# Startup of the Q projection: head loads split into halves with their own semaphores, moved K-block boundaries, one bank order for the first block, GpSimd constants moved to the front

A Trainium2 kernel in raw Bass for eight cores, reviewed for correctness before it was run.

## The reference

~~~python
import numpy as np
import jax
import jax.numpy as jnp
def _softmax(x, axis=-1):
    return jax.nn.softmax(x, axis=axis)
def _gelu(x):
    return jax.nn.gelu(x, approximate=True)
def _silu(x):
    return jax.nn.silu(x)
def _sigmoid(x):
    return jax.nn.sigmoid(x)
def _layernorm(x, axis=-1, eps=1e-5):
    m = jnp.mean(x, axis=axis, keepdims=True)
    v = jnp.var(x, axis=axis, keepdims=True)
    return (x - m) / jnp.sqrt(v + eps)
def _scatter_add(tgt, idx, src, axis=0):
    return tgt.at[idx].add(src)
def _segment_sum(src, seg, n):
    return jax.ops.segment_sum(src, seg, n)
kernel_name = 'mk_seq_postln_d1_jaxref_2048_572356'
def setup_inputs(seed: int = 0):
    np.random.seed(seed)
    _w = jnp.asarray
    def _L0_attn_setup():
        import jax, jax.numpy as jnp
        import numpy as np
        D_MODEL = 2048
        NHEAD = 16
        LN_EPS = 1e-05
        key = jax.random.key(seed)
        ks = jax.random.split(key, 6)
        scale = 1.0 / np.sqrt(D_MODEL)
        return {'x': jax.random.normal(ks[0], (4, 4096, D_MODEL), dtype=jnp.float32), 'Wq': jax.random.normal(ks[1], (D_MODEL, D_MODEL), dtype=jnp.float32) * scale, 'Wv': jax.random.normal(ks[2], (D_MODEL, D_MODEL), dtype=jnp.float32) * scale, 'Wg': jax.random.normal(ks[3], (D_MODEL, D_MODEL), dtype=jnp.float32) * scale, 'Wo': jax.random.normal(ks[4], (D_MODEL, D_MODEL), dtype=jnp.float32) * scale, 'beta': jnp.full((NHEAD,), -0.2, dtype=jnp.float32), 'ln_g': jnp.ones((D_MODEL,), dtype=jnp.float32), 'ln_b': jnp.zeros((D_MODEL,), dtype=jnp.float32)}
    _L0_attn_in = _L0_attn_setup()
    def _L0_ffn_setup():
        import jax, jax.numpy as jnp
        import numpy as np
        HIDDEN = 2048
        INTER = 8192
        BATCH, LOCAL_SEQ = (2, 4096)
        key = jax.random.key(seed)
        k1, k2, k3 = jax.random.split(key, 3)
        h_shard = jax.random.normal(k1, (BATCH, LOCAL_SEQ, HIDDEN), dtype=jnp.float32)
        w_gate_up = jax.random.normal(k2, (2 * INTER, HIDDEN), dtype=jnp.float32) * 0.02
        w_down = jax.random.normal(k3, (HIDDEN, INTER), dtype=jnp.float32) * 0.02
        return {'h_shard': h_shard, 'w_gate_up': w_gate_up, 'w_down': w_down}
    _L0_ffn_in = _L0_ffn_setup()
    _d = {
        "L0_attn_x": _L0_attn_in["x"],
        "L0_attn_Wq": _L0_attn_in["Wq"],
        "L0_attn_Wv": _L0_attn_in["Wv"],
        "L0_attn_Wg": _L0_attn_in["Wg"],
        "L0_attn_Wo": _L0_attn_in["Wo"],
        "L0_attn_beta": _L0_attn_in["beta"],
        "L0_attn_ln_g": _L0_attn_in["ln_g"],
        "L0_attn_ln_b": _L0_attn_in["ln_b"],
        "L0_ffn_w_gate_up": _L0_ffn_in["w_gate_up"],
        "L0_ffn_w_down": _L0_ffn_in["w_down"],
    }
    _x0 = _d["L0_attn_x"]
    _d["L0_attn_x"] = jax.random.normal(jax.random.fold_in(jax.random.key(seed), 1), (4, 2048, 2048), dtype=_x0.dtype)
    del _x0
    return _d
def reference(L0_attn_x, L0_attn_Wq, L0_attn_Wv, L0_attn_Wg, L0_attn_Wo, L0_attn_beta, L0_attn_ln_g, L0_attn_ln_b, L0_ffn_w_gate_up, L0_ffn_w_down):
    def _L0_attn_ref(x, Wq, Wv, Wg, Wo, beta, ln_g, ln_b):
        import jax, jax.numpy as jnp
        import numpy as np
        D_MODEL = 2048
        NHEAD = 16
        LN_EPS = 1e-05
        B, S, D = x.shape
        H = NHEAD
        Dh = D // H
        q = (x @ Wq).reshape(B, S, H, Dh)
        v = (x @ Wv).reshape(B, S, H, Dh)
        lam = jax.nn.sigmoid(beta)[None, :, None]
        v_t = jnp.moveaxis(v, 1, 0)
        def step(prev, vt):
            new = lam * prev + vt
            return (new, new)
        _, rest = jax.lax.scan(step, v_t[0], v_t[1:])
        states = jnp.concatenate([v_t[:1], rest], axis=0)
        states = jnp.moveaxis(states, 0, 1)
        y = (q * states).reshape(B, S, D)
        mu = jnp.mean(y, axis=-1, keepdims=True)
        var = jnp.var(y, axis=-1, keepdims=True)
        y = (y - mu) * jax.lax.rsqrt(var + LN_EPS) * ln_g + ln_b
        gate = jax.nn.silu(x @ Wg)
        y = y * gate
        return y @ Wo
    def _L0_ffn_ref(h_shard, w_gate_up, w_down):
        import jax, jax.numpy as jnp
        import numpy as np
        HIDDEN = 2048
        INTER = 8192
        BATCH, LOCAL_SEQ = (2, 4096)
        batch, local_seq, hidden = h_shard.shape
        gate_up = jnp.einsum('bsh,oh->bso', h_shard, w_gate_up)
        gate, up = jnp.split(gate_up, 2, axis=-1)
        h = jax.nn.silu(gate) * up
        out = jnp.einsum('bsi,hi->bsh', h, w_down)
        return out
    x = L0_attn_x
    x = _layernorm(x + _L0_attn_ref(x, L0_attn_Wq, L0_attn_Wv, L0_attn_Wg, L0_attn_Wo, L0_attn_beta, L0_attn_ln_g, L0_attn_ln_b), axis=-1)
    x = _layernorm(x + _L0_ffn_ref(x, L0_ffn_w_gate_up, L0_ffn_w_down), axis=-1)
    return x
~~~

## The kernel before

This version passed the check below.

~~~python
import contextlib
import numpy as np
import concourse.bass as bass
import concourse.mybir as mybir
from concourse.bass_utils import run_bass_kernel_spmd
F32 = mybir.dt.float32
BF16 = mybir.dt.bfloat16
AF = mybir.ActivationFunctionType
ALU = mybir.AluOpType
AX = mybir.AxisListType
AP = bass.AP
D = 2048
TOK = 1024
INTER = 8192
H = 16
KT = D // 128
NCH = TOK // 128
NT = 512
NPAIR = INTER // 128
WP = 8
NW = NPAIR // WP
EPS = 1e-5
NWARM = 14
NPAN = 3 * KT - 12
RING = 8
GURING = 4
KB = 1024
BLOCKS = [(0, 2), (2, 7), (7, 16)]
SIDE0 = [[], [(2, 3), (3, 5), (5, 7)], [(7, 9), (9, 11), (11, 13), (13, 15), (15, 16)]]
PANELS = [4, 2, 1]
def sum_count(b, side, g):
    return g // 2 + 1 + 4 * side if b == 0 else 12 + 24 * (b - 1) + 8 * side + g + 1
def bank_of(g):
    return g % 6
def panel_slot(i):
    return i % RING
def panel_count(i):
    return i // RING + 1
def unit_of(u):
    return (u % 4, u // 4) if u < 8 else (u // 2, u % 2)
def pair_done(j):
    return 4 + j + 1 if j < 4 else 2 * j + 2
def last_pieces(ci):
    whole = [(n * 512, 512, n) for n in range(4)]
    return whole if ci < NCH - 1 else whole[:3] + [(1536, 256, 3), (1792, 256, 3)]
ROW_CUTS = (0, 640, 1216, D)
def build_program():
    nc = bass.Bass("TRN2", target_bir_lowering=False)
    dram = lambda n, sh: nc.dram_tensor(n, sh, F32, kind="ExternalInput").ap()
    x_t = dram("x_t", [128, KT * TOK])
    x_loc = dram("x_loc", [TOK, D])
    x_car = dram("x_car", [TOK, D])
    cflag = dram("cflag", [1, 1])
    wq0 = dram("wq0", [128, KT * 512])
    wq12 = dram("wq12", [128, 2 * KT * 512])
    wpan = dram("wpan", [NPAN * 128, KT * 128])
    wo = dram("wo", [128, KT * D])
    wgu = dram("wgu", [NPAIR * 128, 2 * KT * 128])
    wd = dram("wd", [NW * 4 * 128, WP * 512])
    beta16 = dram("beta16", [1, H])
    lng_col = dram("lng_col", [128, KT])
    lnb_col = dram("lnb_col", [128, KT])
    out_loc = nc.dram_tensor("out_loc", [TOK, D], F32, kind="ExternalOutput").ap()
    es = contextlib.ExitStack()
    sem = lambda n: es.enter_context(nc.semaphore(n))
    small = lambda n, sh, dt: es.enter_context(nc.sbuf_tensor(n, sh, dt))
    arena = small("arena", [128, 192 * KB // 4], F32)
    base = nc.sbuf_base - 192 * KB
    RA, RB, RC, RD = base, base + 32 * KB, base + 64 * KB, base + 128 * KB
    at = lambda n, sh, dt, off: nc.alloc_sbuf_tensor_at(n, sh, dt, offset=off)
    act = at("act", [128, NCH * D], BF16, RA)
    x_f = at("x_f", [128, 2 * TOK], F32, RA)
    w_f = at("w_f", [128, 2 * 512], F32, RA + 8 * KB)
    xT = at("xT", [128, KT * TOK], BF16, RB)
    gu = at("gu", [128, GURING * 2 * D], BF16, RB)
    wo_s = at("wo_s", [128, KT * D], BF16, RC)
    xcar = at("xcar", [128, NCH * D], BF16, RC + 32 * KB)
    hbuf = at("hbuf", [128, 2 * WP * TOK], BF16, RC)
    wd_s = at("wd_s", [128, 4 * WP * 512], BF16, RC + 32 * KB)
    ring = at("ring", [128, RING * KT * 128], BF16, RD)
    part = [at("part01", [128, 16 * NT], F32, RD + 32 * KB), at("part2", [128, 8 * NT], F32, RC)]
    ring2 = at("ring2", [128, KT * 512], BF16, RC + 16 * KB)
    gate = at("gate", [128, 8 * TOK], BF16, RD + 32 * KB)
    st = at("st", [128, TOK], F32, RD + 48 * KB)
    sq = at("sq", [128, TOK], F32, RD + 52 * KB)
    s1 = at("s1", [128, TOK], F32, RD + 56 * KB)
    s2 = at("s2", [128, TOK], F32, RD + 60 * KB)
    acc = at("acc", [128, NCH * D], F32, RD)
    atmp = small("atmp", [128, 2 * TOK], F32)
    abase = nc.sbuf_base - 8 * KB
    xb = at("xb", [128, 2 * D], BF16, abase)
    xsq = at("xsq", [128, 256], F32, abase)
    sil = small("sil", [128, 2 * NT], F32)
    warm = at("warm", [128, NT], BF16, nc.sbuf_base - 4 * KB)
    wr = at("wr", [128, 128], F32, nc.sbuf_base - 4 * KB)
    junk = at("junk", [128, 2 * NT], F32, nc.sbuf_base - 4 * KB)
    ones = small("ones", [128, 128], F32)
    lng = small("lng", [128, KT], F32)
    lnb = small("lnb", [128, KT], F32)
    lam = small("lam", [128, H], F32)
    ll = small("ll", [128, H], F32)
    cfl = small("cfl", [128, 1], F32)
    rcol = small("rcol", [128, NCH], F32)
    wred = small("wred", [128, NCH * H], BF16)
    x0s = small("x0s", [128, KT], BF16)
    ecol = small("ecol", [128, H * KT], BF16)
    epsc = small("epsc", [128, 1], F32)
    bns = small("bns", [128, 2 * 24], F32)
    mv = small("mv", [128, 2 * 2], F32)
    rn = small("rn", [128, 2 * 2], F32)
    fs = small("fs", [128, 2 * 16], F32)
    fm = small("fm", [128, 2 * 2], F32)
    fv = small("fv", [128, 2], F32)
    fe = small("fe", [128, 2], F32)
    fr = small("fr", [128, 2 * 2], F32)
    P = [es.enter_context(nc.psum_tensor(f"p{i}", [128, 512], F32)) for i in range(8)]
    def act_k(k, n2=None):
        if n2 is None:
            return AP(act, k * 128, [[NCH * D, 128], [D, NCH], [1, 128]])
        return AP(act, n2 * 4 * D + k * 128, [[NCH * D, 128], [D, 4], [1, 128]])
    def as_chunks(t, width, off, n):
        return AP(t, off, [[width, 128], [128, n], [1, 128]])
    d_small = sem("d_small")
    d_h = [sem(f"d_h{k}") for k in range(2)]
    d_st = [[sem(f"d_st{b}_{i}") for i in range(len(p))] for b, p in enumerate(SIDE0)]
    d_ws = [[[sem(f"d_w{b}_{e}_{i}") for i in range(4 // PANELS[b])] for e in (1, 2)] for b in range(3)]
    d_ring = [sem(f"d_ring{i}") for i in range(RING)]
    d_car, d_wo = sem("d_car"), sem("d_wo")
    d_xr = [sem(f"d_xr{i}") for i in range(NCH)]
    d_tr = [sem(f"d_tr{i}") for i in range(NCH)]
    d_gu = [sem(f"d_gu{i}") for i in range(GURING)]
    d_wd = [sem(f"d_wd{i}") for i in range(5)]
    d_out = sem("d_out")
    s_st, s_grp, s_z, s_lst, s_wo = sem("s_st"), sem("s_grp"), sem("s_z"), sem("s_lst"), sem("s_wo")
    s_gate, s_up, s_dn = sem("s_gate"), sem("s_up"), sem("s_dn")
    s_iota, s_fsc = sem("s_iota"), sem("s_fsc")
    s_castw, s_pact, s_table = sem("s_castw"), sem("s_pact"), sem("s_table")
    s_lam, s_ll, s_wexp, s_qev, s_col = sem("s_lam"), sem("s_ll"), sem("s_wexp"), sem("s_qev"), sem("s_col")
    s_sq, s_mu, s_std, s_aff, s_gsil = sem("s_sq"), sem("s_mu"), sem("s_std"), sem("s_aff"), sem("s_gsil")
    s_std2, s_xb, s_fsil = sem("s_std2"), sem("s_xb"), sem("s_fsil")
    s_fsq, s_fstd, s_on2 = sem("s_fsq"), sem("s_fstd"), sem("s_on2")
    s_warm, s_castx, s_pdve = sem("s_warm"), sem("s_cast"), sem("s_pdve")
    s_x0, s_wmul, s_wred, s_e, s_scan = sem("s_x0"), sem("s_wmul"), sem("s_wred"), sem("s_e"), sem("s_scan")
    s_y, s_s1, s_s2, s_msq, s_var = sem("s_y"), sem("s_s1"), sem("s_s2"), sem("s_msq"), sem("s_var")
    s_rstd, s_ln1, s_ar, s_a, s_y2 = sem("s_rstd"), sem("s_ln1"), sem("s_ar"), sem("s_a"), sem("s_y2")
    s_wev, s_bn, s_mv, s_rs2, s_nm2 = sem("s_wev"), sem("s_bn"), sem("s_mv"), sem("s_rs2"), sem("s_nm2")
    s_accn, s_fh, s_dacc = sem("s_accn"), sem("s_fh"), sem("s_dacc")
    s_fsum, s_fmean, s_fvar, s_fsq5 = sem("s_fsum"), sem("s_fmean"), sem("s_fvar"), sem("s_fsq5")
    s_frs, s_fnm, s_on1 = sem("s_frs"), sem("s_fnm"), sem("s_on1")
    def part_of(side, g):
        t = part[side // 2]
        return t, (8 if side == 2 else 16) * NT, (8 * (side % 2) + g) * NT
    blk = es.enter_context(nc.Block())
    @blk.sync
    def _(sy):
        for k in range(2):
            sy.dma_start(x_f[:, k * TOK:(k + 1) * TOK], x_t[:, k * TOK:(k + 1) * TOK]).then_inc(d_h[k], 16)
        sy.wait_ge(s_st, 64)
        sy.dma_start(lam[:, :], AP(beta16.tensor, 0, [[0, 128], [1, H]])).then_inc(d_small, 16)
        sy.dma_start(cfl[:, :], AP(cflag.tensor, 0, [[0, 128], [1, 1]])).then_inc(d_small, 16)
        sy.dma_start(lng[:, :], lng_col).then_inc(d_small, 16)
        sy.dma_start(lnb[:, :], lnb_col).then_inc(d_small, 16)
        for ci in (2, 3, 0, 1, 4, 5, 6, 7):
            if ci < 4:
                sy.wait_ge(s_grp, {2: 60, 3: 64, 0: 68, 1: 72}[ci])
            elif ci == 4:
                sy.wait_ge(s_y2, 12)
            elif ci == 5:
                sy.wait_ge(s_y2, 16)
            sy.dma_start(acc[:, ci * D:(ci + 1) * D],
                         x_loc[ci * 128:(ci + 1) * 128, :]).then_inc(d_xr[ci], 16)
        for c in range(NCH):
            sy.wait_ge(s_wo, 4 * (c + 1))
            sy.wait_ge(s_xb, c + 1)
            sy.dma_start_transpose(AP(act, c * D, [[NCH * D, 128], [128, KT], [1, 128]]),
                                   xb[:, (c % 2) * D:(c % 2 + 1) * D]).then_inc(d_tr[c], 16)
        for ci in range(NCH):
            for e in range(2):
                sy.wait_ge(s_on1, 2 * ci + e + 1)
                sy.dma_start(out_loc[ci * 128:(ci + 1) * 128, ROW_CUTS[e]:ROW_CUTS[e + 1]],
                             acc[:, ci * D + ROW_CUTS[e]:ci * D + ROW_CUTS[e + 1]]).then_inc(d_out, 16)
        sy.wait_ge(d_out, 16 * 3 * NCH)
    @blk.gpsimd
    def _(g):
        def startup(b, i):
            k0, k1 = SIDE0[b][i]
            g.dma_start(xT[:, k0 * TOK:k1 * TOK], x_t[:, k0 * TOK:k1 * TOK]).then_inc(d_st[b][i], 16)
            g.dma_start(ring[:, k0 * 512:k1 * 512], wq0[:, k0 * 512:k1 * 512]).then_inc(d_st[b][i], 16)
        def other_side(b, side, i):
            k0, k1 = BLOCKS[b]
            n = PANELS[b] * (k1 - k0) * 128
            o = k0 * 512 + i * n
            dst = ring[:, KT * 512 + o:KT * 512 + o + n] if side == 1 else ring2[:, o:o + n]
            src = wq12[:, (side - 1) * KT * 512 + o:(side - 1) * KT * 512 + o + n]
            g.dma_start(dst, src).then_inc(d_ws[b][side - 1][i], 16)
        def panel(i):
            s = panel_slot(i)
            if i >= 8:
                g.wait_ge(s_grp, 2 * (i - 8) + 2)
            else:
                g.wait_ge(s_st, 56 if i < 4 else 64)
            g.dma_start(ring[:, s * D:(s + 1) * D],
                        wpan[i * 128:(i + 1) * 128, :]).then_inc(d_ring[s], 16)
        def carry(c):
            g.dma_start(xcar[:, c * D:(c + 1) * D],
                        x_car[c * 128:(c + 1) * 128, :]).then_inc(d_car, 16)
        for b in range(3):
            for i in range(len(SIDE0[b])):
                startup(b, i)
            for side in (1, 2):
                for i in range(4 // PANELS[b]):
                    other_side(b, side, i)
            if b == 0:
                g.iota(rcol[:, :], [[-128, NCH]], base=TOK - 1, channel_multiplier=-1,
                       allow_small_or_imprecise_dtypes=True)
                g.memset(epsc[:, :], EPS).then_inc(s_iota, 1)
        g.memset(fs[:, :], 0.0).then_inc(s_fsc, 1)
        g.wait_ge(s_fsc, 1)
        for m in range(2):
            g.memset(fs[:, m * 16 + 15:m * 16 + 16], EPS * D * D).then_inc(s_fsc, 1)
        g.memset(ones[:, :], 1.0).then_inc(s_iota, 1)
        for i in range(4):
            panel(i)
        for c in range(4):
            carry(c)
        panel(4)
        for c in range(4, NCH):
            carry(c)
        for i in range(5, NPAN):
            panel(i)
            if i % 2 == 1:
                k = (i - 5) // 2
                if k == 0:
                    g.wait_ge(s_pdve, sum_count(2, 2, 7))
                if k == 8:
                    g.wait_ge(s_z, 1)
                g.dma_start(wo_s[:, k * D:(k + 1) * D], wo[:, k * D:(k + 1) * D]).then_inc(d_wo, 16)
        g.wait_ge(s_grp, 72)
        for j in range(NPAIR):
            if j >= GURING:
                g.wait_ge(s_up, pair_done(j - GURING))
            g.dma_start(gu[:, (j % GURING) * 2 * D:(j % GURING + 1) * 2 * D],
                        wgu[j * 128:(j + 1) * 128, :]).then_inc(d_gu[j % GURING], 16)
            if j >= WP and j % 2 == 0:
                si = (j - WP) // 2
                if si == 0:
                    g.wait_ge(s_wo, 32)
                if si >= 4:
                    g.wait_ge(s_dn, 8 * (si - 4) + 8)
                g.dma_start(wd_s[:, (si % 4) * WP * 512:(si % 4 + 1) * WP * 512],
                            wd[si * 128:(si + 1) * 128, :]).then_inc(d_wd[si % 4], 16)
        for n in (0, 1, 3, 2):
            si = 4 * (NW - 1) + n
            if n < 3:
                g.wait_ge(s_dn, 8 * (si - 4) + 8)
                g.dma_start(wd_s[:, n * WP * 512:(n + 1) * WP * 512],
                            wd[si * 128:(si + 1) * 128, :]).then_inc(d_wd[n], 16)
            else:
                g.wait_ge(s_up, pair_done(60))
                g.dma_start(gu[:, 0:WP * 512],
                            wd[si * 128:(si + 1) * 128, :]).then_inc(d_wd[4], 16)
    @blk.tensor
    def _(t):
        t.wait_ge(s_warm, 1)
        for _ in range(NWARM):
            t.matmul(P[7][:, :], warm[:, 0:128], warm[:, :], start=True, stop=True)
        def startup_mm(b, side, g, k):
            p, n2 = g // 2, g % 2
            k0, k1 = BLOCKS[b]
            if side == 0:
                w = ring[:, k * 512 + p * 128:k * 512 + (p + 1) * 128]
            else:
                o = k0 * 512 + (p * (k1 - k0) + k - k0) * 128
                w = ring[:, KT * 512 + o:KT * 512 + o + 128] if side == 1 else ring2[:, o:o + 128]
            return t.matmul(P[g][:, :], w, xT[:, k * TOK + n2 * NT:k * TOK + (n2 + 1) * NT],
                            start=(k == k0), stop=(k == k1 - 1))
        def startup_bank(b, side, g):
            if side == 0 and b == 0:
                return
            b0, side0 = (b, side - 1) if side else (b - 1, 2)
            if b0 == 0 and g % 2:
                t.wait_ge(s_pact, g // 2 + 1 + 4 * side0)
            else:
                t.wait_ge(s_pdve, sum_count(b0, side0, g))
        for b in range(3):
            for k in range(*BLOCKS[b]):
                if b == 0:
                    t.wait_ge(s_castw, k + 1)
                    t.wait_ge(s_castx, 2 * k + 1)
                for i, (k0, k1) in enumerate(SIDE0[b]):
                    if k == k0:
                        t.wait_ge(d_st[b][i], 32)
                for g in ([0, 2, 4, 6, 1, 3, 5, 7] if k == 0 else range(8)):
                    if b == 0 and g == 1:
                        t.wait_ge(s_castx, 2 * k + 2)
                    if k == BLOCKS[b][0]:
                        startup_bank(b, 0, g)
                    mm = startup_mm(b, 0, g, k)
                    if k == BLOCKS[b][1] - 1:
                        mm.then_inc(s_st, 1)
            for side in (1, 2):
                for g in range(8):
                    if g % (2 * PANELS[b]) == 0:
                        t.wait_ge(d_ws[b][side - 1][g // (2 * PANELS[b])], 16)
                    startup_bank(b, side, g)
                    for k in range(*BLOCKS[b]):
                        mm = startup_mm(b, side, g, k)
                    mm.then_inc(s_st, 1)
        def panel_group(i, g, n2):
            s = panel_slot(i)
            for k in range(KT):
                mm = t.matmul(P[bank_of(g)][:, :],
                              ring[:, s * D + k * 128:s * D + (k + 1) * 128],
                              xT[:, k * TOK + n2 * NT:k * TOK + (n2 + 1) * NT],
                              start=(k == 0), stop=(k == KT - 1))
            mm.then_inc(s_grp, 1)
        def bank_free(g):
            old = g - 6
            if old < 0:
                t.wait_ge(s_pdve, sum_count(2, 2, g))
            elif old < 8:
                t.wait_ge(s_qev, old + 1)
            elif old < 40:
                t.wait_ge(s_scan, 2 * ((old - 8) // 2) + (2 if old % 2 == 0 else 1))
            else:
                t.wait_ge(s_gsil, old - 40 + 1)
        for i in range(4):
            t.wait_ge(d_ring[panel_slot(i)], 16 * panel_count(i))
            for n2 in range(2):
                g = 2 * i + n2
                bank_free(g)
                panel_group(i, g, n2)
        t.wait_ge(d_car, 16 * NCH)
        t.wait_ge(s_wred, 1)
        t.wait_ge(s_pdve, sum_count(2, 2, 6))
        for dt in range(KT):
            for c in range(NCH):
                mm = t.matmul(P[6][:, dt * H:(dt + 1) * H],
                              xcar[:, c * D + dt * 128:c * D + (dt + 1) * 128],
                              wred[:, c * H:(c + 1) * H],
                              start=(c == 0), stop=(c == NCH - 1))
        mm.then_inc(s_z, 1)
        for h in range(H):
            i = 4 + h
            t.wait_ge(d_ring[panel_slot(i)], 16 * panel_count(i))
            for e in range(2):
                g = 8 + 2 * h + e
                bank_free(g)
                if e == 1:
                    t.wait_ge(s_col, h + 1)
                panel_group(i, g, 1 - e)
        for dt in range(KT):
            i = 20 + dt
            t.wait_ge(d_ring[panel_slot(i)], 16 * panel_count(i))
            for e in range(2):
                g = 40 + 2 * dt + e
                bank_free(g)
                if dt == 0 and e == 1:
                    t.wait_ge(s_col, H + 1)
                panel_group(i, g, 1 - e)
            if dt in (1, 2):
                f = dt - 1
                if f == 0:
                    t.wait_ge(s_iota, 2)
                    t.wait_ge(s_pdve, sum_count(2, 2, 7))
                    t.wait_ge(s_e, H)
                    t.wait_ge(s_s1, H)
                    t.wait_ge(s_s2, H - 1)
                else:
                    t.wait_ge(s_mu, 1)
                    t.wait_ge(s_var, 1)
                t.matmul(P[6][:, :], ones[:, :], s1[:, f * NT:(f + 1) * NT], start=True, stop=True)
                t.matmul(P[7][:, :], ones[:, :], s2[:, f * NT:(f + 1) * NT],
                         start=True, stop=True).then_inc(s_lst, 1)
        def wo_mm(ci, n, k):
            return t.matmul(P[(4 * ci + n) % 8][:, :],
                            act[:, ci * D + k * 128:ci * D + (k + 1) * 128],
                            wo_s[:, k * D + n * 512:k * D + (n + 1) * 512],
                            start=(k == 0), stop=(k == KT - 1))
        t.wait_ge(d_wo, 16 * KT)
        for n in range(4):
            t.wait_ge(s_gsil, [27, 28, 29, 30][n])
            for k in range(KT - 1):
                t.wait_ge(s_y2, k + 1)
                wo_mm(0, n, k)
        t.wait_ge(s_y2, KT)
        for n in range(4):
            wo_mm(0, n, KT - 1).then_inc(s_wo, 1)
        for ci in range(1, NCH):
            for n in range(4):
                idx = 4 * ci + n
                if idx >= 8:
                    t.wait_ge(s_wev, idx - 7)
                elif idx == 6:
                    t.wait_ge(s_mu, 2)
                    t.wait_ge(s_var, 2)
                for k in range(KT):
                    mm = wo_mm(ci, n, k)
                mm.then_inc(s_wo, 1)
        def unit(u):
            j, n2 = unit_of(u)
            off = (j % GURING) * 2 * D
            gb, ub = P[u % 2], P[2 + u % 2]
            t.wait_ge(d_gu[j % GURING], 16 * (j // GURING + 1))
            if u == 0 or u == 4:
                for c in range(u, u + 4):
                    t.wait_ge(d_tr[c], 16)
            if u < 2:
                t.wait_ge(s_wev, 25 + u)
            else:
                t.wait_ge(s_fsil, u - 1)
            for k in range(KT):
                mm = t.matmul(gb[:, :], gu[:, off + k * 128:off + (k + 1) * 128],
                              AP(act, n2 * 4 * D + k * 128, [[NCH * D, 128], [D, 4], [1, 128]]),
                              start=(k == 0), stop=(k == KT - 1))
            mm.then_inc(s_gate, 1)
            if u < 2:
                t.wait_ge(s_wev, 27 + u)
            else:
                t.wait_ge(s_fh, u - 1)
            for k in range(KT):
                mm = t.matmul(ub[:, :], gu[:, off + D + k * 128:off + D + (k + 1) * 128],
                              AP(act, n2 * 4 * D + k * 128, [[NCH * D, 128], [D, 4], [1, 128]]),
                              start=(k == 0), stop=(k == KT - 1))
            mm.then_inc(s_up, 1)
        def down_mm(w, q, ci, kk, rhs):
            hoff = (w % 2) * WP * TOK + kk * TOK + ci * 128
            return t.matmul(P[4 + q % 4][:, :], hbuf[:, hoff:hoff + 128], rhs,
                            start=(kk == 0), stop=(kk == WP - 1))
        for w in range(NW):
            for jj in range(WP):
                for e in range(2):
                    u = 2 * (w * WP + jj) + e
                    unit(u)
                if w == 0:
                    continue
                for pc in range(4 * jj, 4 * jj + 4):
                    n, ci = pc // 8, pc % 8
                    q = 32 * (w - 1) + pc
                    si = 4 * (w - 1) + n
                    if pc == 0:
                        t.wait_ge(s_fh, 16 * w)
                    if ci == 0:
                        t.wait_ge(d_wd[n], 16 * (si // 4 + 1))
                    if q < 4:
                        t.wait_ge(s_wev, 32)
                    else:
                        t.wait_ge(s_dacc, q - 3)
                    for kk in range(WP):
                        off = n * WP * 512 + kk * 512
                        mm = down_mm(w - 1, q, ci, kk, wd_s[:, off:off + 512])
                    mm.then_inc(s_dn, 1)
        w = NW - 1
        def last_rhs(n, kk, c0, cw):
            if n == 3:
                return gu[:, kk * 512 + c0 % 512:kk * 512 + c0 % 512 + cw]
            return wd_s[:, n * WP * 512 + kk * 512:n * WP * 512 + (kk + 1) * 512]
        for ci in range(NCH):
            for pi, (c0, cw, n) in enumerate(last_pieces(ci)):
                q = 32 * w + 4 * ci + pi
                if ci == 0:
                    t.wait_ge(d_wd[4 if n == 3 else n], 16 if n == 3 else 16 * NW)
                if q == 32 * w:
                    t.wait_ge(s_fh, 16 * NW)
                t.wait_ge(s_dacc, q - 3)
                for kk in range(WP):
                    hoff = (w % 2) * WP * TOK + kk * TOK + ci * 128
                    mm = t.matmul(P[4 + q % 4][:, 0:cw], hbuf[:, hoff:hoff + 128],
                                  last_rhs(n, kk, c0, cw), start=(kk == 0), stop=(kk == WP - 1))
                mm.then_inc(s_dn, 1)
    @blk.scalar
    def _(sc):
        for k in range(2):
            sc.dma_start(w_f[:, k * 512:(k + 1) * 512], wq0[:, k * 512:(k + 1) * 512]).then_inc(d_h[k], 16)
        sc.wait_ge(s_warm, 1)
        sc.activation(junk[:, 512:513], warm[:, 0:1], AF.Copy).then_inc(s_table, 1)
        for k in range(2):
            sc.wait_ge(d_h[k], 32)
            sc.activation(ring[:, k * 512:(k + 1) * 512], w_f[:, k * 512:(k + 1) * 512],
                          AF.Copy).then_inc(s_castw, 1)
        for side in range(3):
            for g in range(1, 8, 2):
                sc.wait_ge(s_st, 8 * side + g + 1)
                pt, _, off = part_of(side, g)
                sc.activation(pt[:, off:off + NT], P[g][:, :], AF.Copy).then_inc(s_pact, 1)
        sc.wait_ge(d_small, 64)
        sc.activation(lam[:, :], lam[:, :], AF.Sigmoid).then_inc(s_lam, 1)
        sc.wait_ge(s_lam, 1)
        sc.activation(ll[:, :], lam[:, :], AF.Ln).then_inc(s_ll, 1)
        for g in range(8):
            if g == 2:
                sc.wait_ge(s_wmul, 1)
                sc.activation(wr[:, :], wr[:, :], AF.Exp).then_inc(s_wexp, 1)
            dt, n2 = 12 + g // 2, g % 2
            sc.wait_ge(s_grp, g + 1)
            sc.activation(act_k(dt, n2), as_chunks(P[bank_of(g)], 512, 0, 4), AF.Copy).then_inc(s_qev, 1)
        def column(h):
            if h == 0:
                sc.wait_ge(s_grp, 7)
            else:
                sc.wait_ge(s_grp, 8 + 2 * h)
            if h < H:
                sc.wait_ge(s_e, h + 1)
            col = AP(xT, 0, [[KT * TOK, 128], [TOK, KT]])
            src = ecol[:, h * KT:(h + 1) * KT] if h < H else x0s[:, :]
            sc.activation(col, src, AF.Copy).then_inc(s_col, 1)
        def square(h):
            sc.wait_ge(s_y, h + 1)
            if h >= 2:
                sc.wait_ge(s_s2, h - 1)
            dst = s2 if h == 0 else sq
            sc.activation(as_chunks(dst, TOK, 0, NCH), act_k(h), AF.Square).then_inc(s_sq, 1)
        for h in range(H):
            column(h)
            if h >= 2:
                square(h - 2)
        square(H - 2)
        column(H)
        square(H - 1)
        def silu(dt):
            for e in range(2):
                gi, n2 = 2 * dt + e, 1 - e
                if dt >= 8:
                    sc.wait_ge(s_y2, dt - 7)
                sc.wait_ge(s_grp, 40 + gi + 1)
                off = (dt % 8) * TOK + n2 * NT
                sc.activation(gate[:, off:off + NT], P[bank_of(40 + gi)][:, :],
                              AF.Silu).then_inc(s_gsil, 1)
        def mean_and_std(f):
            sl = slice(f * NT, (f + 1) * NT)
            sc.wait_ge(s_lst, f + 1)
            sc.activation(s1[:, sl], P[6][:, :], AF.Copy, scale=1.0 / D).then_inc(s_mu, 1)
            sc.wait_ge(s_var, f + 1)
            sc.activation(s2[:, sl], s2[:, sl], AF.Sqrt, bias=epsc[:, 0:1]).then_inc(s_std, 1)
        def affine(k):
            sc.wait_ge(s_a, k + 1)
            if k >= 2:
                sc.wait_ge(s_y2, k - 1)
            dst = st if k % 2 == 0 else sq
            sc.activation(dst[:, :], atmp[:, (k % 2) * TOK:(k % 2 + 1) * TOK], AF.Identity,
                          scale=lng[:, k:k + 1], bias=lnb[:, k:k + 1]).then_inc(s_aff, 1)
        sc.wait_ge(s_iota, 1)
        silu(0)
        silu(1)
        mean_and_std(0)
        silu(2)
        mean_and_std(1)
        silu(3)
        for dt in range(4, KT):
            for k in ([2 * dt - 8, 2 * dt - 7] if dt < 8 else [dt]):
                affine(k)
            silu(dt)
        def ln2(c):
            m = (c % 2) * 2
            sc.wait_ge(s_mv, c + 1)
            sc.activation(rn[:, m:m + 1], mv[:, m + 1:m + 2], AF.Sqrt,
                          bias=epsc[:, 0:1]).then_inc(s_std2, 1)
            sc.wait_ge(s_nm2, c + 1)
            if c >= 2:
                sc.wait_ge(d_tr[c - 2], 16)
            sc.activation(xb[:, (c % 2) * D:(c % 2 + 1) * D], acc[:, c * D:(c + 1) * D], AF.Identity,
                          scale=rn[:, m:m + 1], bias=rn[:, m + 1:m + 2]).then_inc(s_xb, 1)
        def ffn_silu(u):
            sc.wait_ge(s_gate, u + 1)
            if u >= 2:
                sc.wait_ge(s_fh, u - 1)
            sc.activation(sil[:, (u % 2) * NT:(u % 2 + 1) * NT], P[u % 2][:, :],
                          AF.Silu).then_inc(s_fsil, 1)
        for c in range(NCH):
            ln2(c)
        for u in range(2 * NPAIR):
            ffn_silu(u)
        sc.wait_ge(s_fsc, 3)
        for ci in range(NCH):
            m = ci % 2
            for n, (c0, cw, _) in enumerate(last_pieces(ci)[:4]):
                q = 32 * (NW - 1) + 4 * ci + n
                sc.wait_ge(s_dacc, q + 1)
                if ci >= 2:
                    sc.wait_ge(s_fsum, ci - 1)
                if 4 * ci + n >= 2:
                    sc.wait_ge(s_fsq, 4 * ci + n - 1)
                sc.activation(junk[:, (n % 2) * NT:(n % 2) * NT + cw],
                              acc[:, ci * D + c0:ci * D + c0 + cw], AF.Square, scale=float(D) ** 0.5,
                              accum_out=fs[:, m * 16 + 8 + n:m * 16 + 9 + n]).then_inc(s_fsq, 1)
            sc.wait_ge(s_fvar, ci + 1)
            sc.activation(fr[:, 2 * m:2 * m + 1], fv[:, m:m + 1], AF.Sqrt,
                          scale=-1.0 / (D * D)).then_inc(s_fstd, 1)
            sc.wait_ge(s_fnm, ci + 1)
            sl = slice(ci * D + ROW_CUTS[2], (ci + 1) * D)
            sc.activation(acc[:, sl], acc[:, sl], AF.Identity, scale=fr[:, 2 * m:2 * m + 1],
                          bias=fr[:, 2 * m + 1:2 * m + 2]).then_inc(s_on2, 1)
            sc.wait_ge(s_on2, ci + 1)
            sc.dma_start(out_loc[ci * 128:(ci + 1) * 128, ROW_CUTS[2]:D], acc[:, sl]).then_inc(d_out, 16)
    @blk.vector
    def _(v):
        v.memset(warm[:, :], 0.0).then_inc(s_warm, 1)
        for k in range(2):
            v.wait_ge(d_h[k], 32)
            for n2 in range(2):
                o = k * TOK + n2 * NT
                v.tensor_copy(xT[:, o:o + NT], x_f[:, o:o + NT]).then_inc(s_castx, 1)
        for side in range(3):
            for g in range(0, 8, 2):
                v.wait_ge(s_st, 8 * side + g + 1)
                pt, _, off = part_of(side, g)
                v.tensor_copy(pt[:, off:off + NT], P[g][:, :]).then_inc(s_pdve, 1)
        for b in range(1, 3):
            for side in range(3):
                for g in range(8):
                    pt, width, off = part_of(side, g)
                    v.wait_ge(s_st, 24 * b + 8 * side + g + 1)
                    if b == 1:
                        if g % 2:
                            v.wait_ge(s_pact, 4 * side + g // 2 + 1)
                        else:
                            v.wait_ge(s_pdve, sum_count(0, side, g))
                        v.tensor_add(pt[:, off:off + NT], P[g][:, :],
                                     pt[:, off:off + NT]).then_inc(s_pdve, 1)
                    else:
                        v.wait_ge(s_pdve, sum_count(1, side, g))
                        v.tensor_add(act_k(4 * side + g // 2, g % 2), as_chunks(P[g], NT, 0, 4),
                                     as_chunks(pt, width, off, 4)).then_inc(s_pdve, 1)
        v.wait_ge(s_ll, 1)
        v.wait_ge(s_iota, 1)
        for c in range(NCH):
            op = v.tensor_scalar_mul(wr[:, c * H:(c + 1) * H], ll[:, :], rcol[:, c:c + 1])
        op.then_inc(s_wmul, 1)
        v.wait_ge(s_wexp, 1)
        v.tensor_scalar_mul(wred[:, :], wr[:, :], cfl[:, 0:1]).then_inc(s_wred, 1)
        for d in d_st:
            for piece in d:
                v.wait_ge(piece, 32)
        v.wait_ge(s_castx, 4)
        v.tensor_copy(x0s[:, :], AP(xT, 0, [[KT * TOK, 128], [TOK, KT]])).then_inc(s_x0, 1)
        v.wait_ge(s_x0, 1)
        v.wait_ge(s_z, 1)
        for h in range(H):
            v.scalar_tensor_tensor(ecol[:, h * KT:(h + 1) * KT],
                                   AP(P[6], h, [[512, 128], [H, KT]]), lam[:, h:h + 1],
                                   x0s[:, :], ALU.mult, ALU.add).then_inc(s_e, 1)
        v.wait_ge(s_qev, 8)
        v.wait_ge(s_pdve, sum_count(2, 2, 7))
        for h in range(H):
            decay = AP(lam, h, [[H, 128], [0, NT]])
            v.wait_ge(s_grp, 8 + 2 * h + 2)
            if h:
                v.wait_ge(s_y, h)
            v.tensor_tensor_scan(st[:, 0:NT], decay, P[bank_of(8 + 2 * h + 1)][:, :], 0.0,
                                 ALU.mult, ALU.add).then_inc(s_scan, 1)
            v.wait_ge(s_scan, 2 * h + 1)
            v.tensor_tensor_scan(st[:, NT:TOK], decay, P[bank_of(8 + 2 * h)][:, :],
                                 st[:, NT - 1:NT], ALU.mult, ALU.add).then_inc(s_scan, 1)
            v.wait_ge(s_scan, 2 * h + 2)
            v.tensor_mul(act_k(h), act_k(h), as_chunks(st, TOK, 0, NCH)).then_inc(s_y, 1)
            v.wait_ge(s_y, h + 1)
            if h == 0:
                v.tensor_copy(as_chunks(s1, TOK, 0, NCH), act_k(h)).then_inc(s_s1, 1)
            else:
                v.wait_ge(s_s1, h)
                v.tensor_add(as_chunks(s1, TOK, 0, NCH), as_chunks(s1, TOK, 0, NCH),
                             act_k(h)).then_inc(s_s1, 1)
            if h >= 2:
                v.wait_ge(s_sq, h)
                if h >= 3:
                    v.wait_ge(s_s2, h - 2)
                v.tensor_add(s2[:, :], s2[:, :], sq[:, :]).then_inc(s_s2, 1)
        v.wait_ge(s_sq, H)
        v.wait_ge(s_s2, H - 2)
        v.tensor_add(s2[:, :], s2[:, :], sq[:, :]).then_inc(s_s2, 1)
        for f in range(2):
            sl = slice(f * NT, (f + 1) * NT)
            v.wait_ge(s_mu, f + 1)
            v.tensor_mul(st[:, sl], s1[:, sl], s1[:, sl]).then_inc(s_msq, 1)
            v.wait_ge(s_msq, f + 1)
            v.scalar_tensor_tensor(s2[:, sl], P[7][:, :], 1.0 / D, st[:, sl],
                                   ALU.mult, ALU.subtract).then_inc(s_var, 1)
            v.wait_ge(s_std, f + 1)
            v.reciprocal(s2[:, sl], s2[:, sl]).then_inc(s_rstd, 1)
            v.wait_ge(s_rstd, f + 1)
            v.scalar_tensor_tensor(s1[:, sl], s1[:, sl], -1.0, s2[:, sl],
                                   ALU.mult, ALU.mult).then_inc(s_ln1, 1)
        v.wait_ge(s_ln1, 2)
        def normalise(k):
            if k >= 2:
                v.wait_ge(s_aff, k - 1)
            a = as_chunks(atmp, 2 * TOK, (k % 2) * TOK, NCH)
            v.tensor_mul(a, act_k(k), as_chunks(s2, TOK, 0, NCH)).then_inc(s_ar, 1)
            v.wait_ge(s_ar, k + 1)
            v.tensor_add(a, a, as_chunks(s1, TOK, 0, NCH)).then_inc(s_a, 1)
        normalise(0)
        for k in range(KT):
            if k + 1 < KT:
                normalise(k + 1)
            v.wait_ge(s_aff, k + 1)
            v.wait_ge(s_gsil, 2 * k + 2)
            src = st if k % 2 == 0 else sq
            v.tensor_mul(act_k(k), as_chunks(src, TOK, 0, NCH),
                         as_chunks(gate, 8 * TOK, (k % 8) * TOK, NCH)).then_inc(s_y2, 1)
        for ci in range(NCH):
            m = ci % 2
            v.wait_ge(d_xr[ci], 16)
            for n in range(4):
                idx = 4 * ci + n
                sl = acc[:, ci * D + n * 512:ci * D + (n + 1) * 512]
                v.wait_ge(s_wo, idx + 1)
                v.tensor_add(sl, P[idx % 8][:, :], sl).then_inc(s_wev, 1)
                v.wait_ge(s_wev, idx + 1)
                v.bn_stats(bns[:, m * 24 + n * 6:m * 24 + n * 6 + 6], sl).then_inc(s_bn, 1)
            v.wait_ge(s_bn, 4 * ci + 4)
            if ci >= 2:
                v.wait_ge(s_std2, ci - 1)
            v.bn_aggr(mv[:, 2 * m:2 * m + 2], bns[:, m * 24:m * 24 + 24]).then_inc(s_mv, 1)
            v.wait_ge(s_std2, ci + 1)
            v.reciprocal(rn[:, 2 * m:2 * m + 1], rn[:, 2 * m:2 * m + 1]).then_inc(s_rs2, 1)
            v.wait_ge(s_rs2, ci + 1)
            v.scalar_tensor_tensor(rn[:, 2 * m + 1:2 * m + 2], mv[:, 2 * m:2 * m + 1], -1.0,
                                   rn[:, 2 * m:2 * m + 1], ALU.mult, ALU.mult).then_inc(s_nm2, 1)
            v.wait_ge(s_xb, ci + 1)
            v.wait_ge(s_nm2, ci + 1)
            v.tensor_scalar(acc[:, ci * D:(ci + 1) * D], acc[:, ci * D:(ci + 1) * D],
                            rn[:, 2 * m:2 * m + 1], rn[:, 2 * m + 1:2 * m + 2],
                            ALU.mult, ALU.add).then_inc(s_accn, 1)
        def down_sum(q, old, ci, n):
            sl = acc[:, ci * D + n * 512:ci * D + (n + 1) * 512]
            v.wait_ge(s_dn, q + 1)
            if q < 32:
                v.wait_ge(s_accn, NCH)
            else:
                v.wait_ge(s_dacc, old + 1)
            v.tensor_add(sl, sl, P[4 + q % 4][:, :]).then_inc(s_dacc, 1)
        for w in range(NW):
            for jj in range(WP):
                for e in range(2):
                    u = 2 * (w * WP + jj) + e
                    j, n2 = unit_of(u)
                    if w >= 2 and jj == 0 and e == 0:
                        v.wait_ge(s_dn, 32 * (w - 1))
                    if u == 0:
                        v.wait_ge(s_wo, 32)
                    v.wait_ge(s_up, u + 1)
                    v.wait_ge(s_fsil, u + 1)
                    off = (w % 2) * WP * TOK + (j % WP) * TOK + n2 * NT
                    v.tensor_mul(hbuf[:, off:off + NT], sil[:, (u % 2) * NT:(u % 2 + 1) * NT],
                                 P[2 + u % 2][:, :]).then_inc(s_fh, 1)
                if w == 0:
                    continue
                for pc in range(4 * jj, 4 * jj + 4):
                    q = 32 * (w - 1) + pc
                    down_sum(q, q - 32, pc % 8, pc // 8)
        v.wait_ge(s_fsc, 3)
        for ci in range(NCH):
            m = ci % 2
            pieces = last_pieces(ci)
            for pi, (c0, cw, n) in enumerate(pieces):
                q = 32 * (NW - 1) + 4 * ci + pi
                if ci >= 2:
                    v.wait_ge(s_fsum, ci - 1)
                sl = acc[:, ci * D + c0:ci * D + c0 + cw]
                v.wait_ge(s_dn, q + 1)
                v.wait_ge(s_dacc, 32 * (NW - 2) + 8 * n + ci + 1)
                v.scalar_tensor_tensor(sl, P[4 + q % 4][:, 0:cw], 1.0, sl, ALU.mult, ALU.add,
                                       accum_out=fs[:, m * 16 + pi:m * 16 + pi + 1]).then_inc(s_dacc, 1)
            v.wait_ge(s_dacc, 32 * (NW - 1) + 4 * ci + len(pieces))
            if len(pieces) > 4:
                v.scalar_tensor_tensor(xsq[:, 0:cw], sl, float(D), sl, ALU.mult, ALU.mult,
                                       accum_out=fs[:, m * 16 + 12:m * 16 + 13]).then_inc(s_fsq5, 1)
                v.wait_ge(s_fsq5, 1)
            v.wait_ge(s_fsq, 4 * ci + 4)
            v.tensor_reduce(fm[:, 2 * m:2 * m + 2], AP(fs, m * 16, [[32, 128], [8, 2], [1, 8]]),
                            AX.X, ALU.add).then_inc(s_fsum, 1)
            v.wait_ge(s_fsum, ci + 1)
            v.scalar_tensor_tensor(fv[:, m:m + 1], fm[:, 2 * m:2 * m + 1], fm[:, 2 * m:2 * m + 1],
                                   fm[:, 2 * m + 1:2 * m + 2], ALU.mult, ALU.subtract).then_inc(s_fvar, 1)
            v.tensor_scalar_mul(fe[:, m:m + 1], fm[:, 2 * m:2 * m + 1], 1.0 / D).then_inc(s_fmean, 1)
            v.wait_ge(s_fstd, ci + 1)
            v.reciprocal(fr[:, 2 * m:2 * m + 1], fr[:, 2 * m:2 * m + 1]).then_inc(s_frs, 1)
            v.wait_ge(s_frs, ci + 1)
            v.wait_ge(s_fmean, ci + 1)
            v.scalar_tensor_tensor(fr[:, 2 * m + 1:2 * m + 2], fe[:, m:m + 1], -1.0,
                                   fr[:, 2 * m:2 * m + 1], ALU.mult, ALU.mult).then_inc(s_fnm, 1)
            for e in range(2):
                sl = acc[:, ci * D + ROW_CUTS[e]:ci * D + ROW_CUTS[e + 1]]
                v.tensor_scalar(sl, sl, fe[:, m:m + 1], fr[:, 2 * m:2 * m + 1],
                                ALU.subtract, ALU.mult).then_inc(s_on1, 1)
    es.close()
    return nc
_NC_CACHE = {}
def _get_nc():
    if "nc" not in _NC_CACHE:
        _NC_CACHE["nc"] = build_program()
    return _NC_CACHE["nc"]
def _panels(w, width):
    K, N = w.shape
    return w.reshape(K // 128, 128, N // width, width).transpose(2, 1, 0, 3).reshape(
        (N // width) * 128, (K // 128) * width)
def make_in_maps(x, wq, wv, wg, wo, wgu_t, wd_t, beta, lng, lnb):
    wq0 = np.ascontiguousarray(_panels(wq[:, 0:512], 512))
    wq12 = np.empty((128, 2, KT * 512), dtype=np.float32)
    for e in range(2):
        side = wq[:, 512 * (e + 1):512 * (e + 2)].reshape(KT, 128, 4, 128)
        for k0, k1 in BLOCKS:
            wq12[:, e, k0 * 512:k1 * 512] = side[k0:k1].transpose(1, 2, 0, 3).reshape(128, -1)
    wq12 = wq12.reshape(128, 2 * KT * 512)
    wpan = np.ascontiguousarray(np.concatenate(
        [_panels(wq[:, 1536:], 128), _panels(wv, 128), _panels(wg, 128)], axis=0))
    wo_p = np.ascontiguousarray(wo.reshape(KT, 128, D).transpose(1, 0, 2).reshape(128, KT * D))
    gate_p = _panels(wgu_t[:, 0:INTER], 128)
    up_p = _panels(wgu_t[:, INTER:], 128)
    wgu = np.ascontiguousarray(np.concatenate([gate_p, up_p], axis=1))
    wd = np.ascontiguousarray(
        wd_t.reshape(NW, WP, 128, 4, 512).transpose(0, 3, 2, 1, 4).reshape(NW * 4 * 128, WP * 512))
    in_maps = []
    for core in range(8):
        b, half = core // 2, core % 2
        xl = np.ascontiguousarray(x[b, half * TOK:(half + 1) * TOK])
        in_maps.append({
            "x_loc": xl,
            "x_t": np.ascontiguousarray(xl.reshape(TOK, KT, 128).transpose(2, 1, 0).reshape(128, KT * TOK)),
            "x_car": np.ascontiguousarray(x[b, 0:TOK]),
            "cflag": np.array([[1.0 if half == 1 else 0.0]], dtype=np.float32),
            "wq0": wq0, "wq12": wq12, "wpan": wpan, "wo": wo_p, "wgu": wgu, "wd": wd,
            "beta16": beta, "lng_col": lng, "lnb_col": lnb,
        })
    return in_maps
def kernel(L0_attn_x, L0_attn_Wq, L0_attn_Wv, L0_attn_Wg, L0_attn_Wo,
           L0_attn_beta, L0_attn_ln_g, L0_attn_ln_b,
           L0_ffn_w_gate_up, L0_ffn_w_down):
    B, S, _ = L0_attn_x.shape
    f32 = lambda a: np.ascontiguousarray(np.asarray(a, dtype=np.float32))
    x = f32(L0_attn_x)
    in_maps = make_in_maps(
        x, f32(L0_attn_Wq), f32(L0_attn_Wv), f32(L0_attn_Wg), f32(L0_attn_Wo),
        f32(np.asarray(L0_ffn_w_gate_up).T), f32(np.asarray(L0_ffn_w_down).T),
        f32(L0_attn_beta).reshape(1, H),
        f32(f32(L0_attn_ln_g).reshape(KT, 128).T), f32(f32(L0_attn_ln_b).reshape(KT, 128).T))
    res = run_bass_kernel_spmd(_get_nc(), in_maps, core_ids=list(range(8)))
    out = np.empty((B, S, D), dtype=np.float32)
    for core in range(8):
        b, half = core // 2, core % 2
        out[b, half * TOK:(half + 1) * TOK] = res.results[core]["out_loc"]
    return out
~~~

## The change

The change aims to start the tensor engine sooner and feed it more evenly during the first Q-projection blocks. The two head x slices arrive as four half-slices, each with its own semaphore, and the weight casts no longer wait for x. Block 0 visits the even banks before the odd ones on both K steps, with `group_count` giving evacuation the matching counts. The K blocks become 2, 4 and 10 slices, the small GpSimd constants are written before its DMA stream, and two warm-up matmuls are dropped.

~~~diff
--- before.py
+++ after.py
@@ -19,16 +19,19 @@
 NPAIR = INTER // 128
 WP = 8
 NW = NPAIR // WP
 EPS = 1e-5
-NWARM = 14
+NWARM = 12
 NPAN = 3 * KT - 12
 RING = 8
 GURING = 4
 KB = 1024
-BLOCKS = [(0, 2), (2, 7), (7, 16)]
-SIDE0 = [[], [(2, 3), (3, 5), (5, 7)], [(7, 9), (9, 11), (11, 13), (13, 15), (15, 16)]]
+BLOCKS = [(0, 2), (2, 6), (6, 16)]
+SIDE0 = [[], [(2, 3), (3, 4), (4, 6)], [(6, 8), (8, 10), (10, 12), (12, 14), (14, 16)]]
 PANELS = [4, 2, 1]
+ROW_ORDER = [0, 2, 4, 6, 1, 3, 5, 7]
+def group_count(b, side, g):
+    return 24 * b + 8 * side + (ROW_ORDER.index(g) if b == 0 and side == 0 else g) + 1
 def sum_count(b, side, g):
     return g // 2 + 1 + 4 * side if b == 0 else 12 + 24 * (b - 1) + 8 * side + g + 1
 def bank_of(g):
     return g % 6
@@ -120,9 +123,10 @@
         return AP(act, n2 * 4 * D + k * 128, [[NCH * D, 128], [D, 4], [1, 128]])
     def as_chunks(t, width, off, n):
         return AP(t, off, [[width, 128], [128, n], [1, 128]])
     d_small = sem("d_small")
-    d_h = [sem(f"d_h{k}") for k in range(2)]
+    d_hx = [sem(f"d_hx{i}") for i in range(4)]
+    d_hw = [sem(f"d_hw{k}") for k in range(2)]
     d_st = [[sem(f"d_st{b}_{i}") for i in range(len(p))] for b, p in enumerate(SIDE0)]
     d_ws = [[[sem(f"d_w{b}_{e}_{i}") for i in range(4 // PANELS[b])] for e in (1, 2)] for b in range(3)]
     d_ring = [sem(f"d_ring{i}") for i in range(RING)]
     d_car, d_wo = sem("d_car"), sem("d_wo")
@@ -152,10 +156,10 @@
         return t, (8 if side == 2 else 16) * NT, (8 * (side % 2) + g) * NT
     blk = es.enter_context(nc.Block())
     @blk.sync
     def _(sy):
-        for k in range(2):
-            sy.dma_start(x_f[:, k * TOK:(k + 1) * TOK], x_t[:, k * TOK:(k + 1) * TOK]).then_inc(d_h[k], 16)
+        for i in range(4):
+            sy.dma_start(x_f[:, i * NT:(i + 1) * NT], x_t[:, i * NT:(i + 1) * NT]).then_inc(d_hx[i], 16)
         sy.wait_ge(s_st, 64)
         sy.dma_start(lam[:, :], AP(beta16.tensor, 0, [[0, 128], [1, H]])).then_inc(d_small, 16)
         sy.dma_start(cfl[:, :], AP(cflag.tensor, 0, [[0, 128], [1, 1]])).then_inc(d_small, 16)
         sy.dma_start(lng[:, :], lng_col).then_inc(d_small, 16)
@@ -203,23 +207,22 @@
                         wpan[i * 128:(i + 1) * 128, :]).then_inc(d_ring[s], 16)
         def carry(c):
             g.dma_start(xcar[:, c * D:(c + 1) * D],
                         x_car[c * 128:(c + 1) * 128, :]).then_inc(d_car, 16)
+        g.iota(rcol[:, :], [[-128, NCH]], base=TOK - 1, channel_multiplier=-1,
+               allow_small_or_imprecise_dtypes=True)
+        g.memset(epsc[:, :], EPS).then_inc(s_iota, 1)
+        g.memset(fs[:, :], 0.0).then_inc(s_fsc, 1)
+        g.wait_ge(s_fsc, 1)
+        for m in range(2):
+            g.memset(fs[:, m * 16 + 15:m * 16 + 16], EPS * D * D).then_inc(s_fsc, 1)
+        g.memset(ones[:, :], 1.0).then_inc(s_iota, 1)
         for b in range(3):
             for i in range(len(SIDE0[b])):
                 startup(b, i)
             for side in (1, 2):
                 for i in range(4 // PANELS[b]):
                     other_side(b, side, i)
-            if b == 0:
-                g.iota(rcol[:, :], [[-128, NCH]], base=TOK - 1, channel_multiplier=-1,
-                       allow_small_or_imprecise_dtypes=True)
-                g.memset(epsc[:, :], EPS).then_inc(s_iota, 1)
-        g.memset(fs[:, :], 0.0).then_inc(s_fsc, 1)
-        g.wait_ge(s_fsc, 1)
-        for m in range(2):
-            g.memset(fs[:, m * 16 + 15:m * 16 + 16], EPS * D * D).then_inc(s_fsc, 1)
-        g.memset(ones[:, :], 1.0).then_inc(s_iota, 1)
         for i in range(4):
             panel(i)
         for c in range(4):
             carry(c)
@@ -289,9 +292,9 @@
                     t.wait_ge(s_castx, 2 * k + 1)
                 for i, (k0, k1) in enumerate(SIDE0[b]):
                     if k == k0:
                         t.wait_ge(d_st[b][i], 32)
-                for g in ([0, 2, 4, 6, 1, 3, 5, 7] if k == 0 else range(8)):
+                for g in (ROW_ORDER if b == 0 else range(8)):
                     if b == 0 and g == 1:
                         t.wait_ge(s_castx, 2 * k + 2)
                     if k == BLOCKS[b][0]:
                         startup_bank(b, 0, g)
@@ -470,18 +473,18 @@
                 mm.then_inc(s_dn, 1)
     @blk.scalar
     def _(sc):
         for k in range(2):
-            sc.dma_start(w_f[:, k * 512:(k + 1) * 512], wq0[:, k * 512:(k + 1) * 512]).then_inc(d_h[k], 16)
+            sc.dma_start(w_f[:, k * 512:(k + 1) * 512], wq0[:, k * 512:(k + 1) * 512]).then_inc(d_hw[k], 16)
         sc.wait_ge(s_warm, 1)
         sc.activation(junk[:, 512:513], warm[:, 0:1], AF.Copy).then_inc(s_table, 1)
         for k in range(2):
-            sc.wait_ge(d_h[k], 32)
+            sc.wait_ge(d_hw[k], 16)
             sc.activation(ring[:, k * 512:(k + 1) * 512], w_f[:, k * 512:(k + 1) * 512],
                           AF.Copy).then_inc(s_castw, 1)
         for side in range(3):
             for g in range(1, 8, 2):
-                sc.wait_ge(s_st, 8 * side + g + 1)
+                sc.wait_ge(s_st, group_count(0, side, g))
                 pt, _, off = part_of(side, g)
                 sc.activation(pt[:, off:off + NT], P[g][:, :], AF.Copy).then_inc(s_pact, 1)
         sc.wait_ge(d_small, 64)
         sc.activation(lam[:, :], lam[:, :], AF.Sigmoid).then_inc(s_lam, 1)
@@ -594,23 +597,21 @@
             sc.dma_start(out_loc[ci * 128:(ci + 1) * 128, ROW_CUTS[2]:D], acc[:, sl]).then_inc(d_out, 16)
     @blk.vector
     def _(v):
         v.memset(warm[:, :], 0.0).then_inc(s_warm, 1)
-        for k in range(2):
-            v.wait_ge(d_h[k], 32)
-            for n2 in range(2):
-                o = k * TOK + n2 * NT
-                v.tensor_copy(xT[:, o:o + NT], x_f[:, o:o + NT]).then_inc(s_castx, 1)
+        for i in range(4):
+            v.wait_ge(d_hx[i], 16)
+            v.tensor_copy(xT[:, i * NT:(i + 1) * NT], x_f[:, i * NT:(i + 1) * NT]).then_inc(s_castx, 1)
         for side in range(3):
             for g in range(0, 8, 2):
-                v.wait_ge(s_st, 8 * side + g + 1)
+                v.wait_ge(s_st, group_count(0, side, g))
                 pt, _, off = part_of(side, g)
                 v.tensor_copy(pt[:, off:off + NT], P[g][:, :]).then_inc(s_pdve, 1)
         for b in range(1, 3):
             for side in range(3):
                 for g in range(8):
                     pt, width, off = part_of(side, g)
-                    v.wait_ge(s_st, 24 * b + 8 * side + g + 1)
+                    v.wait_ge(s_st, group_count(b, side, g))
                     if b == 1:
                         if g % 2:
                             v.wait_ge(s_pact, 4 * side + g // 2 + 1)
                         else:
~~~

## The check

The check is the build for the chip, then a run in the instruction-level simulator with its race detector on. The run must end, and the outputs must be finite and agree with the reference within bounds. The ways it can end:

A. it passes
B. a data race: two accesses to the same memory (SBUF, PSUM or DRAM) that nothing orders, a PSUM bank conflict among them
C. a semaphore race: a wait that different increments can meet, or an increment or clear that is not ordered with a wait and can change what the wait sees
D. deadlock or hang: instructions wait on each other for ever, whether the build finds the cycle, the simulator stops, or the run times out
E. NaN or inf turns up in an output or on the way
F. wrong values: finite, but they differ from the reference by more than the check allows
G. a read of memory that was never written or still holds another tile's data, or an access out of bounds
H. the build refuses the kernel: no space, an operand or instruction that the hardware rules do not allow, or a check of the builder such as low-precision accumulation
I. the chip stops the program with an error

## The review, before the run

The riskiest part is the meaning of `s_st`, because block 0 now finishes its banks out of numeric order.

**s_st counts.** In block 0, side 0, the PE walks `ROW_ORDER` on k=0 and k=1, and increments at k=1. The finishing order is banks 0, 2, 4, 6, 1, 3, 5, 7.
- `group_count(0, 0, g)` gives 1, 2, 3, 4 for the even banks, which VectorE waits on. It gives 5, 6, 7, 8 for the odd banks, which ScalarE waits on.
- Sides 1 and 2 use `range(8)` and the formula falls back to `8*side+g+1`. Blocks 1 and 2 give `24*b+8*side+g+1`, as before.
- The condition `b == 0` in the PE loop and `b == 0 and side == 0` in the helper select the same groups.
- The total is still 72, so `panel`'s waits on 56 and 64 and SyncE's wait on 64 keep their meaning: block 2 side 0 done, then side 1 done.

**PSUM reuse.** `startup_bank` waits on `s_pact` for odd banks and `s_pdve` for even ones after block 0. Each evacuating engine still handles its own banks in ascending order, so `g // 2 + 1 + 4 * side0` remains exact. VectorE reading P[0] at `s_st` 1 meets the PE in P[2], another bank. The Trainium skill's PSUM page counts collisions per bank and quadrant, so this is safe.

**No cycle.** Side 1 bank 1 needs `s_pact` 1, which needs `s_st` 5, all from side 0 groups already issued. GpSimd's new leading `g.wait_ge(s_fsc, 1)` depends only on its own memset. All startup DMAs remain free of waits on other engines.

**Head loads.** Each `d_hx[i]` and `d_hw[k]` receives one DMA and is waited at 16.
- The cast of half i increments `s_castx` to i+1. The PE waits `2*k+1` before the even banks (n2=0) and `2*k+2` at g=1, before every odd bank. At k=1 these are 3 and 4, matching halves 2 and 3.
- ScalarE no longer waits for x, but its cast reads only `w_f`.
- VectorE no longer waits for the `w_f` load, yet later overwrites that area through `act`. The order is `d_hw`, cast, `s_castw`, PE, `s_st`, VectorE, so it holds.
- `x_f` occupies RA to RA+8 KB and `w_f` starts at RA+8 KB, so they do not overlap.

**Block boundaries.**
- `SIDE0` covers slices 2–5 as (2,3),(3,4),(4,6), and 6–15 as five pairs. There are no gaps or overlaps, and every PE wait fires at a piece's k0.
- Slices 0 and 1 come from the two cast engines, and the DMA pieces start at slice 2.
- In `other_side`, block 1 has two pieces of 2·4·128 = 1024 columns, filling 1024 to 3072. Block 2 has four of 1280, filling 3072 to 8192, the end of `ring2` and of the upper half of `ring`.
- The PE offset `k0*512 + (p*(k1-k0)+k-k0)*128` matches the host's `transpose(1, 2, 0, 3)`, which reads the same `BLOCKS`. A wait at `g % (2*PANELS[b]) == 0` covers exactly the panels of one piece.
- `start` and `stop` follow `BLOCKS[b]`, and fp32 partials are added as before. Numerics change only by summation grouping.

**GpSimd constants.** `rcol`, `epsc`, `fs` and `ones` have their own allocations. `s_iota` still becomes 1 after `epsc` and 2 after `ones`; `s_fsc` ends at 3. The readers are unchanged, and writing earlier overwrites nothing live.

**Other checks.** `NWARM` only changes how many throwaway products land in P[7], which side 0 restarts with `start=True`. The declarations now total 127 semaphores against the 256 on the core that the skill's overview gives, of which some are reserved. `wr`, aliasing `warm`, is written only after VectorE has seen `s_st`, which follows the warm-up reads. `x0s` still waits every `d_st` piece at 32 and `s_castx` at 4.

The place deserving least trust is the pairing of `ROW_ORDER` with `group_count`, where an unconverted `s_st` wait would read an unfinished bank. All three evacuation loops were converted, and the remaining literal waits are on whole sides.

A 0.94, B 0.02, C 0.01, D 0.01, E 0.003, F 0.007, G 0.005, H 0.004, I 0.001

Forecast: A

## The result

The version passed the check. It also gave the right result on a Trainium2 chip.

## An earlier try

An earlier version of this change failed with a data race:

~~~text
PsumBankConflict: PSUM bank conflict (core 0): Activation READ(p1) and the earlier PE WRITE(p1) both use PSUM bank 1, partitions 0-31, and nothing orders them: the earlier instruction is PE instruction #25 and engine Activation is only synchronized with PE instructions through #22. Two engines may not access one 2048-byte PSUM bank within the same 32-partition quadrant at the same time, reads included and whether or not their bytes overlap (here partitions 0-127 on PE and 0-127 on Activation): the bank is one single-ported RAM per partition and the hardware does not arbitrate. On trn2 the NEFF runs to completion and NRT reports TRAINIUM_NC_ERROR_TYPE_PSUM_COLLISION (NRT_EXEC_COMPLETED_WITH_ERR, code 1004), a colliding read can return corrupted data and a colliding Activation or DVE write is mostly dropped; measured for every pairing of a PE write, an Activation read or write and a DVE read or write in one block, clean across quadrants and across banks. Order the two with a semaphore wait, or put them on different banks. (neuron-cc's scheduler fences such pairs, in a pass concourse does not run; Tile serializes the accesses to each PSUM bank.)
[cut]
~~~

From that version to this one:

~~~diff
--- before.py
+++ after.py
@@ -28,6 +28,9 @@
 BLOCKS = [(0, 2), (2, 6), (6, 16)]
 SIDE0 = [[], [(2, 3), (3, 4), (4, 6)], [(6, 8), (8, 10), (10, 12), (12, 14), (14, 16)]]
 PANELS = [4, 2, 1]
+ROW_ORDER = [0, 2, 4, 6, 1, 3, 5, 7]
+def group_count(b, side, g):
+    return 24 * b + 8 * side + (ROW_ORDER.index(g) if b == 0 and side == 0 else g) + 1
 def sum_count(b, side, g):
     return g // 2 + 1 + 4 * side if b == 0 else 12 + 24 * (b - 1) + 8 * side + g + 1
 def bank_of(g):
@@ -290,7 +293,7 @@
                 for i, (k0, k1) in enumerate(SIDE0[b]):
                     if k == k0:
                         t.wait_ge(d_st[b][i], 32)
-                for g in ([0, 2, 4, 6, 1, 3, 5, 7] if b == 0 else range(8)):
+                for g in (ROW_ORDER if b == 0 else range(8)):
                     if b == 0 and g == 1:
                         t.wait_ge(s_castx, 2 * k + 2)
                     if k == BLOCKS[b][0]:
@@ -480,7 +483,7 @@
                           AF.Copy).then_inc(s_castw, 1)
         for side in range(3):
             for g in range(1, 8, 2):
-                sc.wait_ge(s_st, 8 * side + g + 1)
+                sc.wait_ge(s_st, group_count(0, side, g))
                 pt, _, off = part_of(side, g)
                 sc.activation(pt[:, off:off + NT], P[g][:, :], AF.Copy).then_inc(s_pact, 1)
         sc.wait_ge(d_small, 64)
@@ -600,14 +603,14 @@
             v.tensor_copy(xT[:, i * NT:(i + 1) * NT], x_f[:, i * NT:(i + 1) * NT]).then_inc(s_castx, 1)
         for side in range(3):
             for g in range(0, 8, 2):
-                v.wait_ge(s_st, 8 * side + g + 1)
+                v.wait_ge(s_st, group_count(0, side, g))
                 pt, _, off = part_of(side, g)
                 v.tensor_copy(pt[:, off:off + NT], P[g][:, :]).then_inc(s_pdve, 1)
         for b in range(1, 3):
             for side in range(3):
                 for g in range(8):
                     pt, width, off = part_of(side, g)
-                    v.wait_ge(s_st, 24 * b + 8 * side + g + 1)
+                    v.wait_ge(s_st, group_count(b, side, g))
                     if b == 1:
                         if g % 2:
                             v.wait_ge(s_pact, 4 * side + g // 2 + 1)
~~~

## Which parts matter

Each of these was run through the same check:

- the change without its part at lines 207 to 221 (from `for b in range(3):`) of the kernel before: passed the check

## Why

**The completion order of block 0 and the counts on `s_st`.** This is the part the evidence decides. In block 0, side 0, the PE increments `s_st` at k=1, and the change makes that pass follow `for g in (ROW_ORDER if b == 0 else range(8)):`. Banks therefore finish as 0, 2, 4, 6, 1, 3, 5, 7. In the kernel before, only k=0 used that order. The incrementing k=1 pass was numeric, so `8 * side + g + 1` was right there.

The earlier try used the new order but kept the numeric waits:

| Bank | Read by | Numeric wait | Needed |
|---|---|---|---|
| 1 | ScalarE | 2 | 5 |
| 3 | ScalarE | 4 | 6 |
| 5 | ScalarE | 6 | 7 |
| 7 | ScalarE | 8 | 8 |
| 0, 2, 4, 6 | VectorE | 1, 3, 5, 7 | 1, 2, 3, 4 |

So three ScalarE waits were too early, while VectorE's were only late or exact.

The message fits. Number the PE matmuls from 1, with 12 warm-ups and 8 at k=0. Bank 0 at k=1 is then 21, bank 2 is 22, and bank 1 is 25. A wait for 2 synchronises "through #22", and the conflicting write is "#25", into `p1`. The fix, `sc.wait_ge(s_st, group_count(0, side, g))`, makes bank 1 wait for 5.

For sides 1 and 2, and for blocks 1 and 2, `group_count` gives the old numbers. The conversion of the third loop, over blocks 1 and 2, therefore changes nothing in value.

**Reuse of the banks.** Side 1 must not overwrite a bank before it is evacuated. `startup_bank` waits on `s_pact` at `g // 2 + 1 + 4 * side0` for odd banks after block 0, and on `s_pdve` for even ones. Each engine still evacuates its own banks in ascending order, so these counts did not have to change. Putting an evacuation loop in another order would have broken them (not run).

**Head loads.** Each `d_hx[i]` and `d_hw[k]` carries one DMA, waited at 16. The four casts raise `s_castx` to 1 through 4. The PE waits for `2 * k + 1` before the even banks, which read the first half. It waits for `2 * k + 2` at g=1, before any odd bank. That single wait protects all odd banks because bank 1 is the first of them in `ROW_ORDER`. An order with bank 3 before bank 1 could read a half not yet cast, because nothing would order that read after the cast (not run).

**Block boundaries.** `SIDE0` starts every piece inside its own block, so `if k == k0:` meets each piece. Had the block edge stayed at 7 with the new pieces, slice 6 would run in block 1, while the wait for (6, 8) stands in block 2's list (not run). The layout of sides 1 and 2 is derived from `BLOCKS` on both host and device.

**GpSimd constants.** The change without this move also passed, so correctness does not depend on it. In either position `s_iota` becomes 1 after `epsc` and 2 after `ones`, and `s_fsc` ends at 3. The readers' waits are unchanged: `s_iota` at 1 for `rcol` and `epsc`, at 2 for `ones`, and `s_fsc` at 3 for `fs`.

**Not settled.** The tool text of the earlier try is cut and shows only the bank 1 conflict; banks 3 and 5 follow from counting. No run separates the ScalarE conversion from the VectorE ones. No timing is shown, so whether the change is faster is open.

## On a chip

A simulator pass alone would leave open how the engines' real timing behaves, but this version also gave the right result on a Trainium2 chip. What stays open is speed: nothing shown says whether the earlier start, the split head loads or the two fewer warm-up matmuls save time there.

## The review in hindsight

The forecast was right, and the deciding step was counting `s_st` by completion order: "`group_count(0, 0, g)` gives 1, 2, 3, 4 for the even banks" and "5, 6, 7, 8 for the odd banks". The review also named the pairing of `ROW_ORDER` with `group_count` as the place to trust least, which is exactly where the earlier try failed.

One sentence is too broad: "an unconverted `s_st` wait would read an unfinished bank." That holds for ScalarE's banks 1, 3 and 5. VectorE's old waits of 1, 3, 5 and 7 would have been exact or late against 1, 2, 3 and 4, hence safe. ScalarE's bank 7 would have been exact at 8, and the loop over blocks 1 and 2 keeps its old values. Putting old and new counts side by side would have shown that only three waits carry the repair.

## What to carry to other kernels

When a producer's loop is put in another order, recount every wait on its semaphore by the position at which each item finishes, not by its index. A wait that became late does not expose unfinished data, though it can stall an engine or close a cycle of waits, while one that became early can let a reader into a PSUM bank still being written, as the race detector reported for the earlier try. The Trainium skill's PSUM page says the hardware does not arbitrate such a meeting, so in this kernel the count is what keeps writer and reader of one bank apart. Deriving the loop order and the wait values from one list helps to keep them in step, but the conditions that select the list, here `b == 0` in the loop and `b == 0 and side == 0` in the helper, still have to be compared.
